# A change to a kernel

A Trainium2 kernel in raw Bass. Each change is traced through the code before it is run; then its result is given, and at the end why.

## The kernel

This version passes the check below. Parts that the changes do not touch are left out, as marked.

~~~python
from contextlib import ExitStack
import concourse.bass as bass
from concourse import mybir
def build_program(nc, x, ln_w, ln_b, q_w, q_dw, kv_w, kv_dw, proj_w, temperature, w1, w3, w5, wd, wf, out):
    f32, f16, bf16, i32 = mybir.dt.float32, mybir.dt.float16, mybir.dt.bfloat16, mybir.dt.int32
    ALU = mybir.AluOpType
    ACT = mybir.ActivationFunctionType
    AX = mybir.AxisListType
    B, C, H, W = x.shape
    P = 128
    HEADS, GROUPS = 8, 32
    CG = C // GROUPS
    KV = kv_w.shape[0]
    KC = KV // 2
    HD = C // HEADS
    CO = C + KV
    QK = C + KC
# ... lines 18 to 23 left out
    DC = 6
# ... lines 25 to 37 left out
    OR = 3
    BPU = 4
    UR = OR * BPU
    UNITS = -(-H // UR)
    LASTB = -(-(H - (UNITS - 1) * UR) // OR)
    LASTR = H - (UNITS - 1) * UR
    PARTS_OF_T = ((0, 1), (1, 2), (3, 3))
    HC = W // 2
    PC = HC + 2
    RW = 2 * PC
    NPT = 5
    PLAIN = NPT * RW
    BLK = PLAIN + NPT * PC
    PART = 2 * (RW + PC)
    PARTS = ((0, 2 * RW, PART), (PART, PART + 3 * RW, BLK))
# ... lines 53 to 61 left out
    NRT = 9
# ... lines 63 to 67 left out
    with ctx:
        def sb(name, shape, dt=f32):
            return ctx.enter_context(nc.sbuf_tensor(name, shape, dt))
        START = 12
        counted = []
        def sem(name):
            counted.append(ctx.enter_context(nc.semaphore(name)))
            return counted[-1]
# ... lines 76 to 79 left out
        region = sb("region", [P, 26478])
# ... lines 81 to 87 left out
        HL = region[:, 0:GROUPS_QK * SLOT].bitcast(f16).rearrange("p (g h e) -> p g h e", g=GROUPS_QK, h=H)
# ... lines 89 to 127 left out
        S = [work[:, a:a + VR * QK // 2].bitcast(f16).rearrange("p (r c) -> p r c", r=VR) for a in (0, 1024, 1984, 2944)]
# ... lines 129 to 134 left out
        hi, hi2, lo = (ring(k) for k in range(3))
        LOW_AT = 3 * RING // 2
        CSUM_AT = LOW_AT + BPU * BLK // 2
        PLN_AT = CSUM_AT + BPU * NPT * PC
        Y2_AT = PLN_AT + BPU * PLAIN
        ACC_AT = Y2_AT + YR * RW
        OB_AT = ACC_AT + 3 * UR * HC
# ... lines 142 to 144 left out
        acc = f32at(ACC_AT, 3 * UR * HC).rearrange("p (i c n) -> p i c n", i=OR, c=3)
        LOWF_AT, PLNF_AT, CSF_AT, Y2F_AT = LOW_AT, Y2_AT - 5 * PLAIN, RING // 2 + 5 * BLK // 2, RING + 5 * BLK // 2
        YF = OR + 2
        assert LOWF_AT + 5 * BLK // 2 <= PLNF_AT and 5 * NPT * PC <= 5 * BLK // 2 and (YF + 5) * RW <= 5 * BLK // 2
        def buffers(u):
            nb = 5 if u == 0 else unit_blocks(u)
            low_at, pln_at, y2_at, cs_at = (LOWF_AT, PLNF_AT, Y2F_AT, CSF_AT) if u == 0 else (LOW_AT, PLN_AT, Y2_AT, CSUM_AT)
            low = region[0:C, low_at:low_at + nb * BLK // 2].bitcast(f16).rearrange("p (k e) -> p k e", e=BLK)
            pln = f32at(pln_at, nb * PLAIN).rearrange("p (k e) -> p k e", e=PLAIN)
            y2 = f32at(y2_at, (YF if u == 0 else OR * nb + 2) * RW).rearrange("p (r e) -> p r e", e=RW)
            if u == 0:
                cs = [f32at(at, 5 * n * PC).rearrange("p (k e) -> p k e", k=5) for at, n in ((CSF_AT, 2), (CSF_AT + 10 * PC, 3))]
            else:
                whole = f32at(OB_AT if u == 1 else cs_at, nb * NPT * PC).rearrange("p (k e) -> p k e", k=nb)
                cs = [whole[:, :, 3 * PC:], whole[:, :, 0:3 * PC], whole]
            return nb, low, pln, y2, cs
        def new_slots(u, i):
            return (0, 5) if u == 0 else (5 * i + 1, 5 * i + 1 + unit_blocks(u))
# ... lines 163 to 239 left out
        s_y2 = sem("normed_rows")
# ... lines 241 to 244 left out
        s_pl = sem("row_planes")
        s_eta = sem("neighbour_differences")
        s_h = sem("high_parts")
        s_l = sem("low_parts")
        s_ext = pair("parts_placed")
        s_extlo = pair("low_parts_placed")
# ... lines 251 to 257 stand in the diff
        s_acc = sem("output_steps")
        s_res = sem("residual_added")
        s_pre = sem("last_unit_residual_added")
        s_out = sem("output_written")
        NPL, NH, NL, NCV, NACC = 8, 8, 4, 5, 11
        NFP, NPL0 = 13, 9
        later = lambda b, u: b * (UNITS - 1) + u
# ... lines 265 to 280 left out
        class Steps:
            def __init__(self, s, base=0):
                self.s, self.base, self.n = s, base, 0
            def done(self, ins):
                ins.then_inc(self.s, 1)
                self.n += 1
            def value(self):
                return self.base + self.n
        def place_groups(queue, signal, dst, low, at, m, k, part):
            x, z, end = PARTS[part]
            last = z - x
            queue.dma_start(dst[64:96, :, x:z - 2], low[64:96, :, x + 2:z]).then_inc(signal, 16)
            queue.dma_start(lo[64:96, at:at + m, z:end], low[64:96, k:k + m, z:end]).then_inc(signal, 16)
            queue.dma_start(lo[96:P, at:at + m, z:end - 1], low[64:96, k:k + m, z + 1:end]).then_inc(signal, 16)
        def place_first(queue, b, part, tiles=True, groups=True):
            low = buffers(0)[1]
            x, end = PARTS[part][0], PARTS[part][2]
            signal = s_firstp[part]
            queue.wait_ge(s_l, b * UNITS * NL + 2 * part + 2 + START)
            if tiles:
                queue.dma_start(hi[C:P, 0:5, x:end], low[0:32, :, x:end]).then_inc(signal, 16)
                queue.dma_start(hi2[C:P, 0:5, x:end], low[32:64, :, x:end]).then_inc(signal, 16)
                queue.dma_start(lo[0:32, 0:5, x:end], low[64:96, :, x:end]).then_inc(s_firstlo[part], 16)
                queue.dma_start(lo[32:64, 0:5, x:end - 1], low[64:96, :, x + 1:end]).then_inc(s_firstlo[part], 16)
            if groups:
                place_groups(queue, s_firstlo[part], lo[:, 0:5], low, 0, BPU, 1, part)
        def copy_block(queue, i):
            at, to = 5 * i + BPU, 5 * (1 - i)
            for t, rows, x, end in ((hi, slice(0, P), 0, BLK), (hi2, slice(0, P), 0, BLK),
                                    (lo, slice(0, 64), 0, PART - 1), (lo, slice(0, 64), PART, BLK - 1),
                                    (lo, slice(64, 96), 0, 2 * RW - 2), (lo, slice(64, 96), PART, PART + 3 * RW - 2)):
                queue.dma_start(t[rows, to, x:end], t[rows, at, x:end]).then_inc(s_dup[i], 16)
        @block.sync
        def _(sync):
# ... lines 315 to 333 left out
            for s_ in counted:
                sync.sem_inc(s_, START)
# ... lines 336 to 339 left out
            def place_weights():
# ... lines 341 to 346 left out
                for ck in (1, 2):
                    at = NPT + NRT * (ck - 1)
                    for q in range(3):
                        places.append((wp[32 * q:32 * q + 32, at:at + NRT, :], wh[64:C, :, KIND_AT[ck] + q, :]))
# ... lines 351 to 353 left out
            def place_low(b, u):
                i = u % 2
                nb, low = buffers(u)[0:2]
                a, e = new_slots(u, i)
                flat = lambda t: t.rearrange("p s e -> p (s e)")
                sync.wait_ge(s_l, (b * UNITS + u + 1) * NL + START)
                sync.dma_start(flat(hi[C:P, a:e]), flat(low[0:32])).then_inc(s_ext[i], 16)
# ... lines 361 to 368 stand in the diff
                if u == UNITS - 1:
                    sync.wait_ge(s_acc, (b + 1) * UNITS * NACC + START)
                else:
                    sync.wait_ge(s_res, b * (UNITS - 1) + u + 1 + START)
                sync.dma_start(out[b:b + 1, :, rows, :].rearrange("o c h w -> (o c) (h w)"), ob[:, 0:r * W]).then_inc(s_out, 16)
# ... lines 374 to 377 left out
            for b in range(B):
# ... lines 379 to 384 left out
                place_first(sync, b, 0)
                place_first(sync, b, 1, groups=False)
                sync.wait_ge(s_h, (b * UNITS + 1) * NH + START)
                sync.wait_ge(s_cv, b * UNITS * NCV + START)
                for part in range(2):
# ... lines 390 to 396 stand in the diff
                    write_out(b, u)
            sync.wait_ge(s_out, B * UNITS * 16 + START)
        @block.gpsimd
        def _(pool):
            n = [0]
# ... lines 402 to 438 left out
            for j in range(3):
                for d in range(3):
                    at = RES0 + (d + j - 1) % 3
                    turn = small[:, at:at + 1]
                    product = turned if d else V[:, j, :]
                    turning.done(pool.tensor_scalar(product, rawdw[:, :, d], turn, None, ALU.mult))
                    pool.wait_ge(s_V, turning.value())
                    if d:
                        turning.done(pool.tensor_tensor(V[:, j, :], V[:, j, :], turned, ALU.add))
                        pool.wait_ge(s_V, turning.value())
            pool.wait_ge(s_dv, N_QKS)
            turning.done(pool.tensor_scalar(V[:, :, 0:3 * QK], V[:, :, 0:3 * QK], col(QKS, P), None, ALU.mult))
            assert turning.n == N_TURNED
            def split_weights():
                split = Steps(s_split)
                def step(ins):
                    split.done(ins)
                    pool.wait_ge(s_split, split.value())
                pool.wait_ge(s_fold, N_COPIES + 6 + 5)
                h = [folded[:, y].rearrange("p (x c) -> p x c", x=5) for y in range(5)]
                early, late = (W32[:, at:at + 5 * C].rearrange("p (x c) -> p x c", x=5)
                               for at in ((NRT - 2) * 4 * C, (2 * NRT - 2) * 4 * C))
# ... lines 461 to 464 left out
                def take(wrow, a, b_):
                    step(pool.tensor_tensor(wrow, a, b_, ALU.subtract))
                    return wrow
                def columns(rt, row):
                    pairs = row[:, 0:4].rearrange("p (k x) c -> p k x c", x=2)
                    odd, even = pairs[:, :, 1], pairs[:, :, 0]
                    at = fast_at(rt)
                    fast = W32[:, at:at + 8 * C].rearrange("p (x c) -> p x c", x=8)
                    step(pool.tensor_copy(fast[:, 0:2], odd))
                    step(pool.tensor_copy(fast[:, 2:8:5], row[:, 0:5:4]))
                    step(pool.tensor_tensor(fast[:, 3:5], row[:, 2:5:2], odd, ALU.subtract))
                    step(pool.tensor_tensor(fast[:, 5:7], even, odd, ALU.subtract))
                    step(pool.tensor_copy(wh[0:C, rt], fast))
                    for x, end in ((0, 5), (5, 8)) if rt == 8 else ((0, 8),):
                        step(pool.tensor_tensor(wl[0:C, rt, x:end], fast[:, x:end], wh[0:C, rt, x:end], ALU.subtract))
# ... lines 480 to 490 left out
                add(late, h[4], h[4])
                columns(6, add(late, late, h[3]))
                take(late, h[3], h[4])
                add(h[4], h[3], h[4])
                columns(7, late)
                columns(8, h[4])
                step(pool.memset(wp.rearrange("p n c -> p (n c)"), 0.0))
                assert split.n == N_SPLIT
            for b in range(B):
# ... lines 500 to 503 left out
                with pool.Fori(0, AT // 2 - 1) as t2:
# ... lines 505 to 511 left out
                def first_planes():
                    _, _, pln, yb, cs = buffers(0)
                    rows = X[:, 0:(4 * OR + OR) * W].rearrange("p (r j c) -> p r c j", j=HC, c=2)
                    taps = lambda t, c, count: rows[:, t + 1:t + 1 + 4 * OR, c] \
                        .rearrange("p (k t) j -> p k t j", t=OR)[:, :, 0:count]
                    slots = lambda x, end, c: pln[:, 1:5, x * RW:end * RW] \
                        .rearrange("p k (t c j) -> p k t c j", c=2, j=PC)[:, :, :, c, 1:1 + HC]
                    plane = lambda k, end, x: pln[:, k:end, x * RW:(x + 1) * RW]
                    twice = f32at(Y2F_AT + YF * RW, 4 * RW).rearrange("p (k e) -> p k e", k=4)
                    def done(n):
                        pool.wait_ge(s_fp, b * NFP + n + START)
                    def take(dst, a, d):
                        pool.tensor_tensor(dst, a, d, ALU.subtract).then_inc(s_fp, 1)
# ... lines 525 to 528 left out
                    pool.memset(pln.rearrange("p k (q j) -> p (k q) j", j=PC)[:, :, 0:PC:PC - 1], 0.0).then_inc(s_fp, 1)
# ... lines 530 to 545 left out
                def differences(u, whole, half):
                    n = b * UNITS + u
                    nb, _, pln, y2, _ = buffers(whole)
                    at = lambda r: y2[:, r:r + OR * (nb - 1) + 1:OR]
                    if half == 0:
                        pool.wait_ge(s_h, (n - 1) * NH + 4 + START)
                        pool.wait_ge(s_l, n * NL + START)
                        pool.wait_ge(s_y2, later(b, u) + START)
                    pool.tensor_tensor(pln[:, :, (3 + half) * RW:(4 + half) * RW], at(2 + half), at(1 + half), ALU.subtract) \
                        .then_inc(s_eta, 1)
# ... lines 556 to 562 left out
                pool.wait_ge(s_pl, (later(b, UNITS - 2) - 1) * NPL + 6 + START)
                residual(UNITS - 4, UR)
                pool.memset(buffers(UNITS - 1)[3][:, LASTR - 1:], 0.0).then_inc(s_zero, 1)
# ... lines 566 to 571 left out
        def _(pe):
# ... lines 573 to 589 left out
            for t in range(TAPS):
# ... lines 591 to 605 left out
                if t % 5 == 4:
                    setup.done(last)
            pe.wait_ge(s_fmax, 5)
            pe.wait_ge(s_fold, N_COPIES + 5)
            setup.done(mm(ps[0:C, 2, 0:5], ones[:, 0:C], small[0:C, FMAX:FMAX + 5], start=True, stop=True))
            def keep_warm(bank, count):
                for _ in range(count):
                    mm(ps[:, bank, 0:P], ident[:], ident[:], start=True, stop=True)
            def group_mean(st, moment, ready, bank):
                pe.wait_ge(s_st, ready + START)
                st.done(mm(ps[0:C, bank, 0:1], gmean[:], col(moment), start=True, stop=True))
# ... lines 617 to 623 left out
            for b in range(B):
                st = Steps(s_pst, N_PPRE + b * NPST)
                sv = N_PRE + b * NST
                with pe.Fori(0, AT // AD) as t4:
# ... lines 628 to 638 left out
                def depthwise(k2, lows):
                    for i in range(2):
# ... lines 641 to 644 left out
                        pe.wait_ge(s_qkl, b * 2 * GROUPS_QK + (k2 * 2 + i - 1 if lows else 2 * GROUPS_QK) + START)
# ... lines 646 to 656 left out
                with pe.Fori(0, GROUPS_QK) as k2:
                    depthwise(k2, True)
                depthwise(GROUPS_QK, True)
                with pe.Fori(GROUPS_QK + 1, DK // 2) as k2:
                    depthwise(k2, False)
                def turned_values(first, count):
                    for k in range(first, first + count):
# ... lines 664 to 689 left out
                st.done(mm(ps[0:C, 3, 0:KC], att[C:QK, 2 * P:2 * P + C], ident[C:QK, C:QK], start=True, stop=True))
                turned_values(EARLY + 1, 2)
                pe.wait_ge(s_st, sv + N_RNK + START)
                st.done(mm(ps[0:C, 0, 0:KC], att[C:QK, P:P + C], att[C:QK, P + C:P + QK], start=True, stop=True))
                turned_values(EARLY + 3, 2)
                pe.wait_ge(s_st, sv + N_ATT + START)
                st.done(mm(ps[:, 3, 0:C], att[0:C, 3 * P:4 * P], pT[:], start=True, stop=True))
# ... lines 697 to 704 left out
                            pe.wait_ge(s_x1, (b * SETS + k - 2) * 2 + j // 2 + 1 + START)
                        mm(ps[0:C, 4 * (k % 2) + j, :], mblk[VP * j:VP * (j + 1), :],
                           vT[VP * j:VP * (j + 1), k * BANK:(k + 1) * BANK], start=True, stop=True).then_inc(s_o, 1)
                pe.wait_ge(s_x1, (b * SETS + SETS - 1) * 2 + START)
                keep_warm(0, 4)
                group_mean(st, MEAN2, sv + N_MEAN2, 7)
# ... lines 711 to 717 stand in the diff
                        bank = BANKS[2 if last_unit else i][g]
                        if g == 0:
                            if first:
                                pe.wait_ge(s_wt, NPLACES * 16)
                                pe.wait_ge(s_h, n * NH + 4 + START)
# ... lines 723 to 730 stand in the diff
                        elif g == 2:
                            pe.wait_ge(s_t1, n + 1 + START)
                        elif g == 3:
                            pe.wait_ge(s_acc, (n - 1) * NACC + 8 + START)
                        elif last_unit:
                            pe.wait_ge(s_acc, n * NACC + 2 + START)
                        else:
                            pe.wait_ge(s_acc, (n - 1) * NACC + 9 + START)
# ... lines 739 to 745 stand in the diff
                                a = (sum_at(p) if ck == 0 else plain_at(p) + PLANE_AT[ck]) + x
                                return t[0:rows, at + second:at + second + blocks, a:a + HC]
                            rts = [(p, 0)] + ([(SECOND[p], 1)] if p in SECOND else [])
                            steps = []
                            for rt, second in rts:
                                for x_ in range(KIND_TAPS[ck]):
                                    steps.append((wh[:, rt, KIND_AT[ck] + x_, :], window(hi, P, second, x_)))
                                    steps.append((wl[:, rt, KIND_AT[ck] + x_, :], window(hi2, P, second, x_)))
                            n_high = len(steps)
                            if ck == 0:
                                rows = 64 * len(rts)
                                steps.append((wp[0:rows, p, :], window(lo, rows, 0, 0)))
                            else:
                                for rt, second in rts:
                                    steps.append((wp[0:96, NPT + NRT * (ck - 1) + rt, :], window(lo, 96, second, 0)))
# ... lines 761 to 766 stand in the diff
                                    mm(at_, w, src, start=False, stop=True, skip_group_check=True)
                            for k, (w, src) in enumerate(steps):
                                if split and ck > 0 and k >= n_high:
                                    late.append((o, w, src))
                                    continue
# ... lines 772 to 783 stand in the diff
            act.wait_ge(s_pool0, NPOOL)
            for k in range(3):
                act.wait_ge(s_spread, k + 1)
                act.activation(rawdw.rearrange("p m d -> p (m d)")[:, 3 * CO * k:3 * CO * (k + 1)], ps[:, 5 + k, 0:3 * CO],
                               ACT.Copy).then_inc(s_taps, 1)
            act.wait_ge(s_pt, 7)
# ... lines 790 to 807 left out
            for b in range(B):
                sv = N_PRE + b * NST
                act.wait_ge(s_st, sv + START)
                act.wait_ge(s_l, b * UNITS * NL + START)
# ... lines 812 to 824 left out
                with act.Fori(0, 1) as t4:
# ... lines 826 to 833 left out
                with act.Fori(0, AT // AD - 2) as t4:
# ... lines 835 to 853 left out
                def next_sums(c, j, loads, first=False):
# ... lines 855 to 859 left out
                    if first:
# ... lines 861 to 867 left out
                def pair_of(k2, count, first=False, values=False):
                    evict(k2, 0, values)
                    for j in range(count):
                        if j == 1:
                            evict(k2, 1, values)
                        next_sums(k2 * 3 + j, j, b * (11 if j < 2 else 10) + k2 + 1, first and j == 0)
                    if count < 2:
                        evict(k2, 1, values)
                with act.Fori(0, 1) as k2:
                    pair_of(k2, 3, True)
                with act.Fori(1, 10) as k2:
# ... lines 879 to 888 left out
                def values_out(first, count):
                    for k in range(first, first + count):
# ... lines 891 to 910 left out
                def squared(k, half, parts, n):
                    width = 4 * BANK // parts
                    act.wait_ge(s_xs, b * (SETS + 2) + n + START)
                    act.activation(junk[:, 0:width], X[:, bass.ds(k * 4 * BANK + half * width, width)], ACT.Square,
                                   bias=col(MEAN), scale=-1.0, accum_out=tsums[:, bass.ds(2 * SETS + n, 1)]).then_inc(s_xs, 1)
                def squared_halves(k, n):
                    for half in range(2):
                        act.wait_ge(s_x1, (b * SETS + k) * 2 + half + 1 + START)
                        squared(k, half, 2, n + half)
                squared_halves(0, 0)
                with act.Fori(1, SETS - 1) as k:
# ... lines 922 to 924 left out
                one = buffers(0)[2][:, 1:5, 4 * RW:5 * RW].rearrange("p k (c j) -> p k c j", c=2)[:, :, :, 1:1 + HC]
# ... lines 926 to 929 left out
                def rows_normed(u, whole):
                    y2 = buffers(whole)[3]
                    r = YR if whole < UNITS - 1 else LASTR - 1
                    act.activation(y2[:, 0:r].rearrange("p r (c j) -> p r c j", c=2)[:, :, :, 1:1 + HC],
                                   X[:, bass.ds((u * UR + 1) * W, r * W)].rearrange("p (r j c) -> p r c j", j=HC, c=2),
                                   ACT.Identity, bias=col(SBI), scale=col(SA)).then_inc(s_y2, 1)
                def highs(u, i, whole, midway):
                    n = b * UNITS + u
                    nb, _, pln, _, cs = buffers(whole)
                    a, e = new_slots(whole, i)
                    def copied(part, done):
                        x, z, end = PARTS[part]
                        act.wait_ge(s_h, n * NH + done + START)
                        act.activation(hi2[0:C, a:e, x:z], hi[0:C, a:e, x:z], ACT.Copy).then_inc(s_h, 1)
                        act.activation(hi2[0:C, a:e, z:end], hi[0:C, a:e, z:end], ACT.Copy).then_inc(s_h, 1)
                    def plain(dst, part):
                        x, z, end = PARTS[part]
                        src = pln[:, :, 3 * RW:PLAIN] if part == 0 else pln[:, :, 0:3 * RW]
                        act.activation(dst[0:C, a:e, x:z], src, ACT.Copy, scale=1.0 if whole else col(SA)).then_inc(s_h, 1)
                    def sums(dst, part):
                        x, z, end = PARTS[part]
                        src = cs[part]
                        act.activation(dst[0:C, a:e, z:end], src, ACT.Copy, scale=1.0 if whole else col(SA)).then_inc(s_h, 1)
                    if whole == 0:
                        act.wait_ge(s_pl0, b * NPL0 + 3 + START)
                        act.wait_ge(s_fix, b + 1 + START)
                        plain(hi, 0)
                        act.wait_ge(s_pl0, b * NPL0 + 5 + START)
                        act.wait_ge(s_fp, b * NFP + 11 + START)
                        sums(hi, 0)
                        copied(0, 2)
# ... lines 961 to 966 stand in the diff
                    else:
                        act.wait_ge(s_pl, (later(b, u) - 1) * NPL + 6 + START)
                        plain(hi, 1)
                        plain(hi, 0)
                        act.wait_ge(s_pl, later(b, u) * NPL + START)
                        sums(hi, 0)
                        sums(hi, 1)
                        midway()
                        copied(1, 4)
                        copied(0, 4)
                def copy_shared(u, i, k2):
                    n = b * UNITS + u
                    act.wait_ge(s_ext[i], (b * 5 + k2 + i) * EXT + START)
                    act.wait_ge(s_extlo[i], (b * 5 + k2 + i) * EXTLO + START)
                    act.wait_ge(s_cv, n * NCV + START)
                    copy_block(act, i)
                def first_point(u, i, blocks):
# ... lines 984 to 987 left out
                    act.activation(acc[:, 1, :, 0:blocks * HC],
                                   ps[0:C, bank:bank + 2, :].rearrange("p b n -> p (b n)")[:, 0:3 * KCOL]
                                   .rearrange("p (c n) -> p c n", c=3)[:, :, 0:blocks * HC],
                                   ACT.Copy, scale=col(OSC_MHALF)).then_inc(s_t1, 1)
                def window(m, i, k2, whole, ahead):
                    n = b * UNITS + m
                    def midway():
                        if whole > 1:
                            first_point(m, i, BPU)
                        if ahead:
                            rows_normed(m + 2, ahead)
                    act.wait_ge(s_cv, n * NCV + START)
                    if whole > 1:
                        act.wait_ge(s_dup[1 - i], (b * 5 + k2 + i) * DUP + START)
                    highs(m + 1, 1 - i, whole, midway)
                    if whole > 1:
# ... lines 1004 to 1006 left out
                place_first(act, b, 1, tiles=False)
                first_point(0, 0, BPU)
                window(0, 0, 0, 1, 2)
                act.wait_ge(s_l, (b * UNITS + 2) * NL + START)
                place_groups(act, s_extlo[1], lo[:, slice(*new_slots(1, 1))], buffers(1)[1], 5, BPU, 0, 1)
                PAIRS = (UNITS - 3) // 2
                with act.Fori(0, PAIRS - 1) as k2:
# ... lines 1014 to 1018 left out
                first_point(UNITS - 1, 0, LASTB)
        @block.vector
        def _(dve):
            v = nc.vector
            setup = Steps(s_dv)
            def link(steps, ins):
                steps.done(ins)
                dve.wait_ge(steps.s, steps.value())
            def statistics(first, end):
                for m in range(first, end):
# ... lines 1029 to 1064 left out
            def spread_of(st, product, bank, var, spread):
                dve.wait_ge(s_pst, product + START)
                link(st, v.tensor_copy(col(MG), ps[0:C, bank, 0:1]))
                link(st, v.tensor_tensor(col(DEV), col(MEANX), col(MG), ALU.subtract))
# ... lines 1069 to 1078 left out
            def squares_of(st, source):
                link(st, v.tensor_reduce(col(SQ), source[:, AT:], AX.X, ALU.add))
                link(st, v.tensor_scalar(col(VAR), col(SQ), 1.0 / (H * W), None, ALU.mult))
                link(st, v.scalar_tensor_tensor(col(VAR), col(SHIFT), col(SHIFT), col(VAR), ALU.mult, ALU.subtract))
# ... lines 1083 to 1098 left out
            for b in range(B):
# ... lines 1100 to 1144 left out
                def low_parts(k2, i):
                    dve.wait_ge(s_qd, b * DK + k2 * 2 + i + 1 + START)
                    part = lambda at: HL[:, bass.ds(k2, 1), :, at + DC * i:at + DC * (i + 1)] \
                        .rearrange("p o h (k c) -> p (o h) k c", k=2)
                    v.tensor_tensor(part(GC), ps[:, 4 + 2 * i:6 + 2 * i, 0:3 * H].rearrange("p k (c h) -> p h k c", c=3), part(0),
                                    ALU.subtract).then_inc(s_qkl, 1)
# ... lines 1151 to 1177 left out
                spread_of(st, pst + 1, 3, VAR, ALU.subtract)
# ... lines 1179 to 1188 left out
                whole, logits, kscale = att[0:QK, 0:QK], att[0:C, 2 * P:2 * P + KC], att[C:QK, P + C:P + QK]
                link(st, v.scalar_tensor_tensor(square(whole), square(cross), 2.0, both[:, :, 0:GC], ALU.mult, ALU.add))
                link(st, v.scalar_tensor_tensor(whole, whole, 1.0, ident[0:QK, 0:QK], ALU.mult, ALU.mult, accum_out=col(DIAG, QK)))
# ... lines 1192 to 1212 left out
                st.done(v.tensor_copy(mblk, ps[:, 3, 0:C]))
                assert st.n == N_MBLK
                with dve.Fori(0, SETS // 2) as k2:
# ... lines 1216 to 1223 left out
                _, _, pln0, yb, cs0 = buffers(0)
                plane0 = lambda k, x, end: pln0[:, k, x * RW:end * RW]
                def first_done(k):
                    dve.wait_ge(s_pl0, b * NPL0 + k + START)
                def first_block_rows():
                    dve.wait_ge(s_fp, b * NFP + 4 + START)
                    v.tensor_scalar(yb.rearrange("p r (c j) -> p r c j", c=2)[:, 2:, :, 1:1 + HC],
                                    X[:, 0:OR * W].rearrange("p (r j c) -> p r c j", j=HC, c=2),
                                    col(MG), None, ALU.subtract).then_inc(s_pl0, 1)
                    first_done(1)
                    own = yb.rearrange("p r e -> p (r e)")
                    v.tensor_tensor(plane0(0, 3, 5), own[:, 2 * RW:4 * RW], own[:, RW:3 * RW], ALU.subtract).then_inc(s_pl0, 1)
# ... lines 1236 to 1239 left out
                def first_sums():
                    first_done(3)
                    v.tensor_tensor(cs0[0][:, 0, 0:PC], plane0(0, 3, 4)[:, PC:RW], plane0(0, 3, 4)[:, 1:1 + PC],
                                    ALU.add).then_inc(s_pl0, 1)
                    dve.wait_ge(s_fix, b + 1 + START)
                    one = pln0[:, :, 4 * RW:5 * RW]
                    v.tensor_tensor(cs0[0][:, :, PC:2 * PC], one[:, :, PC:RW], one[:, :, 1:1 + PC], ALU.add).then_inc(s_pl0, 1)
                def second_part_edge():
                    own = yb.rearrange("p r e -> p (r e)")
                    v.tensor_tensor(plane0(0, 0, 3), own[:, 2 * RW:], own[:, 0:3 * RW], ALU.subtract).then_inc(s_pl0, 1)
                def second_part():
                    slot = lambda k: pln0[:, :, k * RW:(k + 1) * RW]
# ... lines 1252 to 1256 left out
                    pairs = pln0[:, :, 0:3 * RW].rearrange("p k (q e) -> p k q e", e=RW)
                    v.tensor_tensor(cs0[1].rearrange("p k (q j) -> p k q j", j=PC), pairs[:, :, :, PC:RW],
                                    pairs[:, :, :, 1:1 + PC], ALU.add).then_inc(s_pl0, 1)
                yn = buffers(1)[3]
# ... lines 1261 to 1264 left out
                v.memset(yn.rearrange("p r (c j) -> p (r c) j", c=2)[:, :, 0:PC:PC - 1], 0.0)
# ... lines 1266 to 1268 left out
                link(st, v.tensor_tensor(col(DEV), col(MEAN2), col(MG), ALU.subtract))
                link(st, v.tensor_tensor(col(VAR), col(SHIFT), col(SHIFT), ALU.mult))
                link(st, v.scalar_tensor_tensor(col(VAR), col(DEV), col(DEV), col(VAR), ALU.mult, ALU.subtract))
# ... lines 1272 to 1279 left out
                st.done(v.scalar_tensor_tensor(col(SBI), col(MG), -1.0, col(SA), ALU.mult, ALU.mult))
                assert st.n == N_AFF2
                first_sums()
                def planes(u, whole):
                    n = b * UNITS + u
                    nb, _, pln, y2, cs = buffers(whole)
                    rows = y2.rearrange("p r e -> p (r e)")
                    slot = lambda k: pln[:, :, k * RW:(k + 1) * RW]
                    at = lambda r, count: rows[:, r * RW:r * RW + nb * OR * RW].rearrange("p (k e) -> p k e", k=nb)[:, :, 0:count * RW]
# ... lines 1289 to 1334 stand in the diff
                    def low_of(x, end, src):
                        if whole == 0:
                            v.scalar_tensor_tensor(low[:, :, x:end], src, col(SA), hi[0:C, a:e, x:end],
                                                   ALU.mult, ALU.subtract).then_inc(s_l, 1)
                            return
                        v.tensor_tensor(low[:, :, x:end], src, hi[0:C, a:e, x:end], ALU.subtract).then_inc(s_l, 1)
                    def plain(part, high):
                        x, z, end = PARTS[part]
                        dve.wait_ge(s_h, n * NH + high + START)
                        low_of(x, z, pln[:, :, 3 * RW:PLAIN] if part == 0 else pln[:, :, 0:3 * RW])
                    def sums(part, high):
# ... lines 1346 to 1352 stand in the diff
                        plain(1, 1)
                        plain(0, 2)
                        dve.wait_ge(s_pl, later(b, u) * NPL + START)
                        sums(0, 3)
                        sums(1, 4)
                def product(i, g, blocks):
                    bank = BANKS[i][g]
                    return ps[0:C, bank:bank + 2, :].rearrange("p b n -> p (b n)")[:, 0:3 * KCOL] \
                        .rearrange("p (c n) -> p c n", c=3)[:, :, 0:blocks * HC]
                def first_rows(u, i, blocks):
                    n = b * UNITS + u
                    row = lambda r: acc[:, r, :, 0:blocks * HC]
                    step = lambda dst, g, factor, src: v.scalar_tensor_tensor(
                        row(dst), product(i, g, blocks), col(factor), row(src), ALU.mult, ALU.add).then_inc(s_acc, 1)
# ... lines 1367 to 1377 left out
                def last_rows(u, i, blocks):
                    n = b * UNITS + u
                    row = lambda r: acc[:, r, :, 0:blocks * HC]
                    step = lambda dst, g, factor: v.scalar_tensor_tensor(
                        row(dst), product(i, g, blocks), col(factor), row(dst), ALU.mult, ALU.add).then_inc(s_acc, 1)
# ... lines 1383 to 1387 left out
                def outputs(u, blocks, rows):
                    grid = ob.rearrange("p (k i j c) -> p c i k j", i=OR, j=HC, c=2)[:, :, :, 0:blocks]
                    kind = lambda c: acc[:, rows, c, 0:blocks * HC].rearrange("p i (k j) -> p i k j", j=HC)
                    for c in range(2):
                        v.tensor_tensor(grid[:, c, rows], kind(1 + c), kind(0), ALU.add).then_inc(s_acc, 1)
                def middle_outputs(u, blocks):
# ... lines 1394 to 1396 left out
                    outputs(u, blocks, slice(1, 2))
                def outer_outputs(u, blocks):
                    dve.wait_ge(s_acc, (b * UNITS + u) * NACC + 9 + START)
                    outputs(u, blocks, slice(0, 3, 2))
                def window(m, i, k2, whole):
                    planes(m + 1, whole)
                    middle_outputs(m - 1, BPU)
                    lows(m + 1, 1 - i, k2 + i, whole)
                    last_rows(m - 1, 1 - i, BPU)
                    outer_outputs(m - 1, BPU)
                    first_rows(m, i, BPU)
                dve.wait_ge(s_st, sv + N_AFF2 + START)
                dve.wait_ge(s_split, N_SPLIT)
                second_part_edge()
# ... lines 1411 to 1418 stand in the diff
                    window(k2 * 2 + 2, 0, k2 + 1, 2)
                window(UNITS - 2, 1, (UNITS - 3) // 2, UNITS - 1)
                middle_outputs(UNITS - 2, BPU)
                last_rows(UNITS - 2, 1, BPU)
                outer_outputs(UNITS - 2, BPU)
                first_rows(UNITS - 1, 2, LASTB)
                dve.wait_ge(s_acc, (b * UNITS + UNITS - 1) * NACC + 5 + START)
                rows = X[:, (UNITS - 1) * UR * W:].rearrange("p (r j c) -> p c r j", j=HC, c=2)
                for r in range(OR):
                    n = len(range(r, LASTR, OR))
                    kinds = acc[:, r, 1:3, 0:n * HC].rearrange("p c (k j) -> p c k j", j=HC)
                    v.tensor_tensor(kinds, kinds, rows[:, :, r:LASTR:OR], ALU.add).then_inc(s_pre, 1)
                dve.wait_ge(s_pre, (b + 1) * OR + START)
                middle_outputs(UNITS - 1, LASTB)
                last_rows(UNITS - 1, 2, LASTB)
                outer_outputs(UNITS - 1, LASTB)
# ... lines 1435 to 1452 left out
~~~

## The check

Each version is built for the chip and then run in the instruction-level simulator with its race detector on. The run must end, and the outputs must be finite and agree with the reference within bounds. A version can fail by a data race, a semaphore race, a deadlock, NaN or inf, wrong values, a read of memory that it has not written, or a refusal by the build. The simulator fills memory that was never written with NaN and refuses most reads of bytes that still belong to an earlier tile.

## Change 1, to the kernel above

~~~diff
--- before.py
+++ after.py
@@ -251,7 +251,10 @@
         s_dup = pair("shared_block_copied")
         s_firstp = pair("first_unit_placed")
         s_firstlo = pair("first_unit_low_parts_placed")
+        s_sec = sem("second_unit_first_half_placed")
+        s_seclo = sem("second_unit_first_half_low_parts_placed")
         EXT, EXTLO, DUP, FIRSTP, FIRSTLO = 2 * 16, 8 * 16, 6 * 16, 2 * 16, 5 * 16
+        SECP, SECLO = FIRSTP, FIRSTLO
         NPLACES = 14
         s_cv = sem("convolved_point")
         s_t1 = sem("first_point_copied")
@@ -361,8 +364,30 @@
                 sync.dma_start(flat(hi2[C:P, a:e]), flat(low[32:64])).then_inc(s_ext[i], 16)
                 sync.dma_start(flat(lo[0:32, a:e]), flat(low[64:96])).then_inc(s_extlo[i], 16)
                 sync.dma_start(flat(lo[32:64, a:e])[:, 0:nb * BLK - 1], flat(low[64:96])[:, 1:nb * BLK]).then_inc(s_extlo[i], 16)
-                for part in range(1 if u == 1 else 2):
+                for part in range(2):
                     place_groups(sync, s_extlo[i], lo[:, a:e], low, 5 * i, nb, 0, part)
+            def place_second(b):
+                nb, low = buffers(1)[0:2]
+                a, e = new_slots(1, 1)
+                def tiles(part, signal):
+                    x, end = PARTS[part][0], PARTS[part][2]
+                    sync.dma_start(hi[C:P, a:e, x:end], low[0:32, :, x:end]).then_inc(signal, 16)
+                    if part == 1:
+                        sync.wait_ge(s_sec, (b + 1) * SECP + START)
+                    sync.dma_start(hi2[C:P, a:e, x:end], low[32:64, :, x:end]).then_inc(signal, 16)
+                def lows_of(part, signal):
+                    x, end = PARTS[part][0], PARTS[part][2]
+                    sync.dma_start(lo[0:32, a:e, x:end], low[64:96, :, x:end]).then_inc(signal, 16)
+                    sync.dma_start(lo[32:64, a:e, x:end - 1], low[64:96, :, x + 1:end]).then_inc(signal, 16)
+                sync.wait_ge(s_l, (b * UNITS + 1) * NL + 2 + START)
+                tiles(0, s_sec)
+                lows_of(0, s_seclo)
+                place_groups(sync, s_seclo, lo[:, a:e], low, 5, nb, 0, 0)
+                sync.wait_ge(s_l, (b * UNITS + 2) * NL + START)
+                tiles(1, s_ext[1])
+                lows_of(1, s_extlo[1])
+                sync.wait_ge(s_seclo, (b + 1) * SECLO + START)
+                sync.sem_inc(s_extlo[1], 3 * 16)
             def write_out(b, u):
                 r = LASTR if u == UNITS - 1 else UR
                 rows = slice(u * UR, u * UR + r)
@@ -390,7 +415,7 @@
                     sync.wait_ge(s_firstp[part], (b + 1) * FIRSTP + START)
                     sync.wait_ge(s_firstlo[part], (b + 1) * FIRSTLO + START)
                 copy_block(sync, 0)
-                place_low(b, 1)
+                place_second(b)
                 for u in range(UNITS):
                     if u + 2 < UNITS:
                         place_low(b, u + 2)
@@ -711,7 +736,7 @@
                 keep_warm(0, 4)
                 group_mean(st, VG, sv + N_VG2, 7)
                 keep_warm(0, 22)
-                def unit(u, i, k2, first, blocks, last_unit=False):
+                def unit(u, i, k2, first, blocks, last_unit=False, second=False):
                     n = b * UNITS + u
                     at = 5 * i
                     for g, p in enumerate(POINTS):
@@ -723,8 +748,12 @@
                                 pe.wait_ge(s_firstp[0], (b + 1) * FIRSTP + START)
                             else:
                                 pe.wait_ge(s_dup[1 - i], (b * 5 + k2 + i) * DUP + START)
-                                pe.wait_ge(s_h, (n + 1) * NH + START)
-                                pe.wait_ge(s_ext[i], (b * 5 + k2 + i) * EXT + START)
+                                if second:
+                                    pe.wait_ge(s_h, n * NH + 4 + START)
+                                    pe.wait_ge(s_sec, (b + 1) * SECP + START)
+                                else:
+                                    pe.wait_ge(s_h, (n + 1) * NH + START)
+                                    pe.wait_ge(s_ext[i], (b * 5 + k2 + i) * EXT + START)
                             pe.wait_ge(s_acc, (n - 1) * NACC + 2 + START)
                         elif g == 1:
                             pe.wait_ge(s_acc, (n - 1) * NACC + 5 + START)
@@ -739,7 +768,10 @@
                         if first and g == 2:
                             pe.wait_ge(s_h, n * NH + 8 + START)
                             pe.wait_ge(s_firstp[1], (b + 1) * FIRSTP + START)
-                        split, late = g == 0 or first and g == 2, []
+                        if second and g == 2:
+                            pe.wait_ge(s_h, (n + 1) * NH + START)
+                            pe.wait_ge(s_ext[i], (b * 5 + k2 + i) * EXT + START)
+                        split, late = g == 0 or (first or second) and g == 2, []
                         for c, ck in enumerate((1, 2, 0)):
                             o = ps[0:C, bank:bank + 2, :].rearrange("p b n -> p (b n)")[:, ck * KCOL:ck * KCOL + blocks * HC]
                             def window(t, rows, second, x):
@@ -761,6 +793,8 @@
                             if split and ck == 0:
                                 if first:
                                     pe.wait_ge(s_firstlo[g // 2], (b + 1) * FIRSTLO + START)
+                                elif second and g == 0:
+                                    pe.wait_ge(s_seclo, (b + 1) * SECLO + START)
                                 else:
                                     pe.wait_ge(s_extlo[i], (b * 5 + k2 + i) * EXTLO + START)
                                 for at_, w, src in late:
@@ -772,12 +806,11 @@
                                 last = mm(o, w, src, start=k == 0, stop=k == len(steps) - 1, skip_group_check=split and ck > 0)
                         last.then_inc(s_cv, 1)
                 unit(0, 0, 0, True, BPU)
-                with pe.Fori(0, (UNITS - 3) // 2) as k2:
+                unit(1, 1, 0, False, BPU, second=True)
+                with pe.Fori(1, (UNITS - 1) // 2) as k2:
+                    unit(k2 * 2, 0, k2, False, BPU)
                     unit(k2 * 2 + 1, 1, k2, False, BPU)
-                    unit(k2 * 2 + 2, 0, k2 + 1, False, BPU)
-                k2 = (UNITS - 3) // 2
-                unit(UNITS - 2, 1, k2, False, BPU)
-                unit(UNITS - 1, 0, k2 + 1, False, LASTB, True)
+                unit(UNITS - 1, 0, (UNITS - 1) // 2, False, LASTB, True)
                 assert st.n == NPST
         @block.scalar
         def _(act):
@@ -961,6 +994,18 @@
                         act.wait_ge(s_pl0, b * NPL0 + 8 + START)
                         plain(hi, 1)
                         act.wait_ge(s_pl0, b * NPL0 + 9 + START)
+                        sums(hi, 1)
+                        midway()
+                        copied(1, 6)
+                    elif whole == 1:
+                        act.wait_ge(s_pl, (later(b, 1) - 1) * NPL + 3 + START)
+                        plain(hi, 0)
+                        act.wait_ge(s_pl, (later(b, 1) - 1) * NPL + 4 + START)
+                        sums(hi, 0)
+                        copied(0, 2)
+                        act.wait_ge(s_pl, (later(b, 1) - 1) * NPL + 7 + START)
+                        plain(hi, 1)
+                        act.wait_ge(s_pl, later(b, 1) * NPL + START)
                         sums(hi, 1)
                         midway()
                         copied(1, 6)
@@ -1289,46 +1334,61 @@
                     done = lambda k: dve.wait_ge(s_pl, (later(b, u) - 1) * NPL + k + START)
                     dve.wait_ge(s_l, n * NL + START)
                     dve.wait_ge(s_y2, later(b, u) + START)
-                    if whole == 1:
-                        dve.wait_ge(s_h, (n - 1) * NH + 6 + START)
                     if whole == UNITS - 1:
                         dve.wait_ge(s_zero, b + 1 + START)
                     flat = pln.rearrange("p k e -> p (k e)").rearrange("p (q e) -> p q e", e=RW)
                     def wide(steps=1):
                         v.tensor_tensor(pln[:, :, 0:3 * RW], at(2, 3), at(0, 3), ALU.subtract).then_inc(s_pl, steps)
-                    def narrow():
-                        v.tensor_tensor(pln[:, :, 3 * RW:PLAIN], at(2, 2), at(1, 2), ALU.subtract).then_inc(s_pl, 1)
                     def point_0_and_inf():
                         v.scalar_tensor_tensor(slot(0), slot(0), -2.0, slot(1), ALU.mult, ALU.add).then_inc(s_pl, 1)
                         v.scalar_tensor_tensor(slot(2), slot(1), -2.0, slot(2), ALU.mult, ALU.add).then_inc(s_pl, 1)
                     def points_1():
                         v.scalar_tensor_tensor(slot(3), slot(3), -2.0, slot(4), ALU.mult, ALU.add).then_inc(s_pl, 1)
                         v.scalar_tensor_tensor(slot(4), at(1, 1), -2.0, slot(4), ALU.mult, ALU.add).then_inc(s_pl, 1)
-                    if whole == 1:
-                        narrow()
-                    wide(1 if whole == 1 else 2)
-                    if whole == 1:
-                        done(1)
-                    if whole > 1:
-                        done(2)
-                        point_0_and_inf()
-                        dve.wait_ge(s_eta, (b * (UNITS - 2) + u - 1) * 2 + START)
-                        points_1()
-                    else:
-                        points_1()
-                        done(2)
-                        point_0_and_inf()
+                    wide(2)
+                    done(2)
+                    point_0_and_inf()
+                    dve.wait_ge(s_eta, (b * (UNITS - 2) + u - 1) * 2 + START)
+                    points_1()
                     done(6)
                     v.tensor_tensor(cs[2].rearrange("p k (q j) -> p (k q) j", j=PC), flat[:, :, PC:RW], flat[:, :, 1:1 + PC],
                                     ALU.add).then_inc(s_pl, 2)
+                _, _, pln1, y21, cs1 = buffers(1)
+                rows1 = y21.rearrange("p r e -> p (r e)")
+                at1 = lambda r, count: rows1[:, r * RW:r * RW + BPU * OR * RW] \
+                    .rearrange("p (k e) -> p k e", k=BPU)[:, :, 0:count * RW]
+                slot1 = lambda k: pln1[:, :, k * RW:(k + 1) * RW]
+                def second_done(k):
+                    dve.wait_ge(s_pl, (later(b, 1) - 1) * NPL + k + START)
+                def second_sums(x, end):
+                    pairs = pln1[:, :, x * RW:end * RW].rearrange("p k (q e) -> p k q e", e=RW)
+                    v.tensor_tensor(cs1[2][:, :, x * PC:end * PC].rearrange("p k (q j) -> p k q j", j=PC),
+                                    pairs[:, :, :, PC:RW], pairs[:, :, :, 1:1 + PC], ALU.add).then_inc(s_pl, 1)
+                def second_unit_first_half():
+                    dve.wait_ge(s_l, (b * UNITS + 1) * NL + START)
+                    dve.wait_ge(s_y2, later(b, 1) + START)
+                    dve.wait_ge(s_h, b * UNITS * NH + 6 + START)
+                    v.tensor_tensor(pln1[:, :, 3 * RW:PLAIN], at1(2, 2), at1(1, 2), ALU.subtract).then_inc(s_pl, 1)
+                    second_done(1)
+                    v.scalar_tensor_tensor(slot1(3), slot1(3), -2.0, slot1(4), ALU.mult, ALU.add).then_inc(s_pl, 1)
+                    v.scalar_tensor_tensor(slot1(4), at1(1, 1), -2.0, slot1(4), ALU.mult, ALU.add).then_inc(s_pl, 1)
+                    second_done(3)
+                    second_sums(3, 5)
+                def second_unit_second_half():
+                    v.tensor_tensor(pln1[:, :, 0:3 * RW], at1(2, 3), at1(0, 3), ALU.subtract).then_inc(s_pl, 1)
+                    second_done(5)
+                    v.scalar_tensor_tensor(slot1(0), slot1(0), -2.0, slot1(1), ALU.mult, ALU.add).then_inc(s_pl, 1)
+                    v.scalar_tensor_tensor(slot1(2), slot1(1), -2.0, slot1(2), ALU.mult, ALU.add).then_inc(s_pl, 1)
+                def second_unit_last_sums():
+                    second_done(7)
+                    second_sums(0, 3)
                 def lows(u, i, k2, whole, part=None):
                     n = b * UNITS + u
                     nb, low, pln, _, cs = buffers(whole)
                     a, e = new_slots(whole, i)
                     if whole == 1:
-                        for half in range(2):
-                            dve.wait_ge(s_firstp[half], (b + 1) * FIRSTP + START)
-                            dve.wait_ge(s_firstlo[half], (b + 1) * FIRSTLO + START)
+                        dve.wait_ge(s_firstp[part], (b + 1) * FIRSTP + START)
+                        dve.wait_ge(s_firstlo[part], (b + 1) * FIRSTLO + START)
                     if whole > 1:
                         dve.wait_ge(s_ext[1 - i], (b * 5 + k2) * EXT + START)
                         dve.wait_ge(s_extlo[1 - i], (b * 5 + k2) * EXTLO + START)
@@ -1346,7 +1406,7 @@
                         x, z, end = PARTS[part]
                         dve.wait_ge(s_h, n * NH + high + START)
                         low_of(z, end, cs[part])
-                    if whole == 0:
+                    if whole < 2:
                         plain(part, (1, 5)[part])
                         sums(part, (2, 6)[part])
                     else:
@@ -1411,8 +1471,11 @@
                 lows(0, 0, 0, 0, 0)
                 second_part()
                 lows(0, 0, 0, 0, 1)
-                planes(1, 1)
-                lows(1, 1, 0, 1)
+                second_unit_first_half()
+                second_unit_second_half()
+                lows(1, 1, 0, 1, 0)
+                second_unit_last_sums()
+                lows(1, 1, 0, 1, 1)
                 first_rows(0, 0, BPU)
                 with dve.Fori(0, (UNITS - 3) // 2) as k2:
                     window(k2 * 2 + 1, 1, k2, 2)
~~~

### Trace

1. Hunks in order.
- New semaphores `s_sec`, `s_seclo`; SECP = 32, SECLO = 80.
- `place_low` places both parts; new `place_second` writes `hi`, `hi2` slots 6:10 and `lo` slots 5:10 by part.
- Sync calls `place_second(b)` for unit 1.
- PE `unit` gains `second`: new waits at g = 0, g = 2, split at g = 2; loop re-peeled.
- ACT `highs` gets a `whole == 1` branch.

2. Counts, b = 0, START omitted. `later(0,1) = 1`, so the `s_pl` base is 0. First half: narrow 1, slots 3 and 4 give 2, 3, sums 4. Second half: 5, 6, 7; last sums 8 = NPL. ACT branch: 2 + 2 + 2 + 2 = 8 = NH. `s_sec`: 2 DMAs = 32. `s_seclo`: 2 + 3 DMAs = 80. `s_ext[1]`: 32 = EXT. `s_extlo[1]`: sync 32, ACT's `place_groups` 48, `sem_inc` 48, total 128 = EXTLO. All match.

3. Can the `s_extlo[1]` wait be met by a partial set? Unit 1 waits (0 + 0 + 1)·128, the full sum. The next increments come from `place_low(3)` behind `s_l` ≥ 16. DVE's `lows` for unit 2 waits `s_ext[1 - i]`, `s_extlo[1 - i]` at `(b*5 + k2)` = 1 with i = 0, so 128 is observed first. The `sem_inc` follows `s_seclo` ≥ 80, so 128 also implies the part-0 low DMAs landed. `s_ext[1]` = 32 implies `s_sec` = 32, because the `hi2` DMA is issued behind that wait. Closed by those two sync waits.

4. PE loop. The shapes are left out; with `b * 5` per pair semaphore, UNITS = 11 fits: old loop k2 = 0..3 gave units 1..8, then 9 (k2 4), 10 (k2 5). New: unit 1 (k2 0), k2 = 1..4 gives (2,1), (3,1) … (8,4), (9,4), then 10 with k2 5. Old unit 2 had k2 1, unit 3 had k2 1, unit 9 had 4. Same arguments.

5. Shadowing of `second`. `for rt, second in rts` rebinds the parameter in `unit`'s own scope. At g = 0 the head waits see True. After the first `ck` loop, `second` equals the last entry of `rts`: 1 if p is in SECOND, else 0. This affects every unit, including the first.
- `elif second and g == 0` at ck == 0: depends on POINTS[0] in SECOND. For ck == 0, `rows = 64 * len(rts)` runs before it, and ck = 0 is the last of (1, 2, 0), so `second` is already rebound.
- `if second and g == 2`: depends on POINTS[1] in SECOND.

6. What are POINTS and SECOND? The lines are left out. NPT = 5 and NRT = 9 mean four of the five points have a second row tile. PARTS part 0 holds planes 3, 4, and the first unit's g = 0, 1 wait only on part 0, so POINTS[0], POINTS[1] are 3 and 4. Planes 0 and 2 are named `point_0_and_inf`. The one point without a second tile is not printed; at least one of 3, 4 has one. Each case follows.

7. Case POINTS[1] in SECOND, first unit, g = 2. `second` = 1, so PE waits `s_h` ≥ 8 (already waited) and `s_ext[0]` ≥ (0+0+0)·32 = 0. Harmless. `split` unchanged as `first`. For later units at g = 2: the waits repeat those of g = 0, satisfied; `split` turns True, the wait at ck == 0 is `s_extlo[i]`, satisfied; late matmuls are deferred. With `start=k == 0` for ck = 1, 2, 0 into a two-bank region, a later `start` clears written bits of the bank. KCOL is not printed, and the layout holds for any g since `o` is formed alike: whether deferred accumulation is right depends on offsets only, and g = 0 defers over the same offsets within its bank pair. Harmless. For unit 1 it behaves as intended.

8. Case POINTS[0] in SECOND, units 2 and up, g = 0. The branch `elif second and g == 0` is taken: PE waits `s_seclo` ≥ 80, long satisfied, in place of `s_extlo[i]`. The late matmuls and ck = 0 step then read `lo[.., at:at+blocks(+1)]`, written by `place_low(u)` DMAs on `s_extlo[i]`. Does another wait order them? `s_ext[i]` covers only the two `hi` DMAs; the Trainium skill, "DMA: Bandwidth & Descriptors", states that only a DMA's full completion count shows its data landed, and the `lo` DMAs are issued after. `s_dup[1 - i]` covers unit u−1's block, behind `s_extlo[1-i]`. `s_h` ≥ (n+1)·8 is ACT's highs for unit u, which do not wait for these DMAs. `s_acc` (n−1)·11 + 2 comes from `first_rows(u−1)`, which DVE issues after `lows(u)` but without waiting on `s_extlo[i]` for unit u. Nothing orders them: a race on `lo`, unit 2, slots 1:5.

9. Case POINTS[0] not in SECOND. Then POINTS[1] is. Unit 1 at g = 0 falls to `s_extlo[1]` ≥ 128. Deadlock? It needs `s_l` ≥ 8, ACT's `place_groups` after `first_point(0)` and `window(0)`, which wait `s_cv` of unit 0 only. It completes; no fault. Opposite case, POINTS[0] in and POINTS[1] out: unit 1 also skips its g = 2 waits, and races on `hi` part 1 earlier.

10. Which case? `split_weights` gives partial evidence: `late = h4 + h4 + h3` for tile 6, `h3 − h4` for 7, `h3 + h4` for 8, all from rows 3 and 4 of a 5-row filter split as 3 + 2. With the trailing taps (h3, h4, 0), the point at infinity takes the last tap, zero, so it is the point with no second tile; the ±1 points take `h3 ± h4` (tiles 7, 8). DVE's `points_1` forms slots 3 and 4, and infinity lies in slot 0 or 2. So both 3 and 4 are in SECOND, and step 8 applies with step 7.

11. Remaining places. `second_sums(3,5)` reads `pairs[..., 1:1 + PC]` and `PC:RW` inside each row, after `second_done(3)`; it writes `whole[:, :, 3*PC:]` = `cs[0]`, read by ACT after 4. `second_unit_second_half` writes slots 0:3 of the plane buffer, behind the earlier `s_h` ≥ 6 and `s_l` ≥ 4. `lows(1, part 0)` waits only `s_firstp[0]`, `s_firstlo[0]`, yet writes part-0 columns of slots at LOW_AT, where unit 0's `low` has the same BLK stride, so part-1 readers touch other columns. `place_second` part 0 writes ring slots 6:10 behind `s_l` ≥ 6, after DVE's last reads of unit 0's `yb`, which lies in `lo` from slot 5 on; `copy_block(sync, 0)` writes slot 5, and the second and third group DMAs use `at = 5`, slots 5:9, columns z:end of partitions 64 up, which `copy_block` does not copy. Unit 1, g = 0 needs `hi2` part 0: `s_h` ≥ 12 covers `copied(0, 2)`. These close.

12. Weighing. Counts balance and no deadlock appears. The rebinding of `second` removes PE's `s_extlo[i]` wait at g = 0 for units 2 to 10, leaving the `lo` DMA writes unordered against matmul reads on every schedule; the detector should report it at unit 2. The membership of POINTS[0] in SECOND is inferred from the weight construction, not printed. The forecast is a data race.

Verdict before the run: it fails with a data race (chance of passing: 10 in 100).

### Result

The version failed with a data race.

~~~text
RaceCondition: Single-core race (core 0)
READ(region) without proper synchronization with prior op WRITE(region) that updates low_parts_placed0 to 28, but this READ only waited on low_parts_placed0 >= 0. The prior op is SDMA packets on HWDGE queue of SP (qSPDynamicHW) engines 0,1,2,3,4,5,6,7,8,9,10,11,12,13,14,15 (#105 on engine 0).
Prior Instruction I-268 :  SP DMACopy out=[dt.float16@region_set+20790:[[52956, 32], [1, 3960]]] in=[dt.float16@region_set+3418884:[[52956, 32], [1, 3960]]] queue=qSPDynamicHW mode=Copy oob_is_err=True cce_op=AluOpType.bypass single_packet=False ant_dge_precooked=False  update:S[low_parts_placed0]+=16
Current Instruction I-3032 :  PE Matmult wait:S[second_unit_first_half_low_parts_placed]>=92 out=[dt.float32@ps_set+256:[[4096, 96], [1, 256]]] in=[dt.float16@region_set+19932:[[52956, 96], [990, 4], [1, 64]], dt.float16@W16_set+14688:[[16032, 96], [1, 96]]] start_tensor_calc=False stop_tensor_calc=True tile_size=(128, 128) tile_position=(0, 0) 
~~~

## Trying a fix

Step 8 found this, through the rebinding in step 5. The PE wait for 92 is SECLO + START = 80 + 12; the SP copy taking `low_parts_placed0` to 28 = 12 + 16 is unit 2's first `lo` DMA. The flag needs a name that `rts` never rebinds.

~~~diff
--- before.py
+++ after.py
@@ -737,5 +737,5 @@
                 group_mean(st, VG, sv + N_VG2, 7)
                 keep_warm(0, 22)
-                def unit(u, i, k2, first, blocks, last_unit=False, second=False):
+                def unit(u, i, k2, first, blocks, last_unit=False, by_half=False):
                     n = b * UNITS + u
                     at = 5 * i
@@ -749,5 +749,5 @@
                             else:
                                 pe.wait_ge(s_dup[1 - i], (b * 5 + k2 + i) * DUP + START)
-                                if second:
+                                if by_half:
                                     pe.wait_ge(s_h, n * NH + 4 + START)
                                     pe.wait_ge(s_sec, (b + 1) * SECP + START)
@@ -769,8 +769,8 @@
                             pe.wait_ge(s_h, n * NH + 8 + START)
                             pe.wait_ge(s_firstp[1], (b + 1) * FIRSTP + START)
-                        if second and g == 2:
+                        if by_half and g == 2:
                             pe.wait_ge(s_h, (n + 1) * NH + START)
                             pe.wait_ge(s_ext[i], (b * 5 + k2 + i) * EXT + START)
-                        split, late = g == 0 or (first or second) and g == 2, []
+                        split, late = g == 0 or (first or by_half) and g == 2, []
                         for c, ck in enumerate((1, 2, 0)):
                             o = ps[0:C, bank:bank + 2, :].rearrange("p b n -> p (b n)")[:, ck * KCOL:ck * KCOL + blocks * HC]
@@ -794,5 +794,5 @@
                                 if first:
                                     pe.wait_ge(s_firstlo[g // 2], (b + 1) * FIRSTLO + START)
-                                elif second and g == 0:
+                                elif by_half and g == 0:
                                     pe.wait_ge(s_seclo, (b + 1) * SECLO + START)
                                 else:
@@ -807,5 +807,5 @@
                         last.then_inc(s_cv, 1)
                 unit(0, 0, 0, True, BPU)
-                unit(1, 1, 0, False, BPU, second=True)
+                unit(1, 1, 0, False, BPU, by_half=True)
                 with pe.Fori(1, (UNITS - 1) // 2) as k2:
                     unit(k2 * 2, 0, k2, False, BPU)
~~~

Units 2 and up return to the `s_extlo[i]` wait at g = 0; only unit 1 takes `s_seclo`, then `s_h`, `s_ext[1]` and `s_extlo[1]` at g = 2. No count, buffer or DMA changes. The main risk is a second fault hidden by the first, in buffer reuse between units 0 and 1, whose layout is partly left out. The counts in step 2 balance, so a pass is likely. Chance of passing: 82 in 100.

The patched version passed the check.

The pass confirms that a flag which `rts` does not rebind closes the race, with no second fault behind it in the simulator; the patched version was not run on a chip. The patch cures the fault: units 2 and up wait on `s_extlo[i]` again. It gives up nothing of the change, since unit 1 keeps its waits by half. All four printed tests of the flag are renamed, and no other place needs mending.

## Why change 1 failed

A loop target inside a function rebinds a parameter of the same name, and the code after it reads the last value bound. In the passing kernel `for rt, second in rts:` was harmless: no branch read the name, and every unit after the first awaited `s_extlo[i]` at `g == 0`.

The Trainium skill, "DMA: Bandwidth & Descriptors", states that only a DMA's full semaphore count shows its data landed. A chip could thus read stale low parts (not run).

The trace in hindsight. The forecast was right. Steps 5 and 8 decided it and hold.

Step 7 is false where it says of later units "the wait at ck == 0 is `s_extlo[i]`, satisfied". With g = 0 diverted to `s_seclo`, it is that unit's first wait on `s_extlo[i]` and can block.

Steps 4 (UNITS = 11), 6 and 10 (POINTS, SECOND) rested on left-out lines. The wait on 92 over an i = 0 ring confirms POINTS[0] in SECOND. POINTS[1] in SECOND is only likely, since no unit-1 race was reported first. The matmul's output at offset 256, 256 wide, makes KCOL likely 256, which step 7 left open. The patched version passed with the deferred matmuls of unit 1 at g = 2 in place.

To carry over. When a flag parameter is added to a function that emits waits, search the body for loops or assignments that bind the same name. Evaluate each branch with the value the name holds at that point, and list which waits each caller then gets.
